# A change to a kernel

A Trainium2 kernel in raw Bass. Each change is traced through the code before it is run; then its result is given, and at the end why.

## The inputs

From the reference program:

~~~python
kernel_name = 'mk_xattn_ffn_d1_seqx_r4_c09d8c'
~~~

The reference program's inputs, by name, type and shape:

~~~text
x: float32 [8, 100, 256]
ctx_1024: float32 [8, 361, 256]
L0_ffn_ln1_g: float32 [256]
L0_ffn_ln1_b: float32 [256]
L0_ffn_attn_w: float32 [256, 256]
L0_ffn_ln2_g: float32 [256]
L0_ffn_ln2_b: float32 [256]
L0_ffn_gate_w: float32 [8, 256]
L0_ffn_gate_proj: float32 [8, 1024, 256]
L0_ffn_up_proj: float32 [8, 1024, 256]
L0_ffn_down_proj: float32 [8, 256, 1024]
~~~

## The kernel

This version passes the check below. Parts that the changes do not touch are left out, as marked.

~~~python
from contextlib import ExitStack
import concourse.bass as bass
from concourse import mybir
# ... lines 4 to 9 stand in the diff
NB = 8
J = 100
NI = 361
H = 256
HC = H // 128
F = 1024
FC = F // 128
NE = 8
BR = 25
KB = 16
CB = 5
NC = 3
CR = CB * BR
LAST = NI - (NC - 1) * CR
W = J + NC * CB - 1
END_K, END_R = (NI - 1) // BR, (NI - 1) % BR
G = 4
# ... lines 27 to 32 stand in the diff
        def sb(name, shape, dt=F32):
            return stack.enter_context(nc.sbuf_tensor(name, shape, dt))
        def sem(name):
            return stack.enter_context(nc.semaphore(name))
# ... lines 37 to 42 stand in the diff
        shared = sb("shared", [128, HC * NB * NC * CR])
        trail = sb("trail", [128, W + 1, 2 * BR + 1], BF16)
        stage = sb("stage", [128, NC, NB, J])
        ctxn = sb("ctxn", [128, NC, NB, H])
        xs = sb("xs", [128, NB, H])
        xn = sb("xn", [128, NB, H])
        xT = sb("xT", [128, HC, NB, J])
        attn_w = sb("attn_w", [128, HC, H])
        gate_w = sb("gate_w", [128, HC, NE])
        ln_w = sb("ln_w", [128, 4, HC])
        ident = sb("ident", [128, 128])
        sel = sb("sel", [NB, NB, CR])
        seed = sb("seed", [128, 2 * BR], BF16)
        first = sb("first", [128, 2])
        bn6 = sb("bn6", [128, NB, 6])
        mv = sb("mv", [128, NB, 2])
        std = sb("std", [128, NB])
        rstd = sb("rstd", [128, NB])
        sq = sb("sq", [128, H])
        aa = sb("aa", [128, NC, NB])
        bb = sb("bb", [128, NB])
        bbT = sb("bbT", [NB, J])
        eps = sb("eps", [128, 1])
        best = sb("best", [128, 2, BR])
        step_in = sb("step_in", [128, 2, 2 * BR], BF16)
        top = sb("top", [128, NB, 8])
        logit = sb("logit", [128, NB, NE])
        topi = sb("topi", [128, NB, 8], U32)
# ... lines 71 to 81 stand in the diff
        assert 2 * NA <= half.shape[1]
# ... lines 83 to 90 stand in the diff
        s_small = sem("small_loaded")
        s_w = [sem(f"expert_loaded{i}") for i in range(RING)]
        s_pool = sem("constants_ready")
        s_v = sem("vector_step")
        s_var = sem("variances_ready")
        s_std = sem("std_ready")
        s_norm = sem("normed_ready")
        s_tr = sem("transposed")
        s_trc = sem("transposed_copied")
        s_bb = sem("column_norms_ready")
        s_aa = sem("row_norms_ready")
        s_bbp = sem("column_norms_turned")
        s_bbT = sem("column_norms_copied")
        s_dot = sem("products_ready")
        s_sqd = sem("squares_ready")
        s_dist = sem("distances_ready")
        s_skew = [sem(f"distances_skewed{c}") for c in range(NC)]
        s_rows = [sem(f"distance_rows_stored{c}") for c in range(NC)]
        s_prow = [sem(f"path_rows_stored{c}") for c in range(NC)]
        s_back = sem("path_steps")
        s_path = sem("path_copied")
        s_unskew = [sem(f"path_staged{c}") for c in range(NC)]
        s_exp = sem("expanded")
        s_x2 = sem("residual_added")
        s_y = sem("second_norm")
        s_z = sem("third_norm")
        s_att = sem("attn_ready")
# ... lines 118 to 123 stand in the diff
        s_silu = sem("silu_ready")
        s_hid = sem("hidden_ready")
# ... lines 126 to 136 stand in the diff
            sp.dma_start(ctxT[:, :, :, 0:NI], ctx_t).then_inc(s_ct, 16)
            for c in range(NC):
                n = CR if c < NC - 1 else LAST
                sp.dma_start(ctxn[0:n, c, :, :], ctx_n[c * CR:c * CR + n, :, :]).then_inc(s_cn, 16)
            sp.dma_start(attn_w[:, :, :], attn_t).then_inc(s_small, 16)
            sp.dma_start(gate_w[:, :, :], gate_t).then_inc(s_small, 16)
            sp.dma_start(ln_w[:, :, :], ln).then_inc(s_small, 16)
            sp.wait_ge(s_pool, 1)
            for c in range(NC):
                sp.wait_ge(s_dist, 2 * (c + 1))
                sp.dma_start(rows_out[c * CR:(c + 1) * CR, :, :], stage[0:CR, c, :, :]).then_inc(s_rows[c], 16)
            for c in range(NC):
                sp.wait_ge(s_rows[c], 16)
                for k in range(c * CB, (c + 1) * CB):
                    sp.dma_start(big[k:128:KB, :, k:k + J],
                                 rows_out[k * BR:(k + 1) * BR, :, :].rearrange("r b j -> b r j")
                                 ).then_inc(s_skew[c], 16)
            def load_expert(e):
                r = weights[:, e % RING, :]
                n = HC * F
                sp.dma_start(r[:, 0:n], gate_proj[e]).then_inc(s_w[e % RING], 16)
                sp.dma_start(r[:, n:2 * n], up_proj[e]).then_inc(s_w[e % RING], 16)
                sp.dma_start(r[:, 2 * n:3 * n], down_proj[e]).then_inc(s_w[e % RING], 16)
            for e in range(RING):
                load_expert(e)
            sp.wait_ge(s_path, NC)
            for k in range(NC * CB):
                sp.dma_start(rows_back[k * BR:(k + 1) * BR, :, :].rearrange("r b j -> b r j"),
                             big[k:128:KB, :, k:k + J]).then_inc(s_prow[k // CB], 16)
# ... lines 166 to 178 stand in the diff
            pool.memset(ident[:, :], 0.0).then_inc(s_pool, 1)
            pool.memset(sel[:, :, :], 1.0).then_inc(s_pool, 1)
            pool.wait_ge(s_pool, 3)
            pool.affine_select(out=ident[:, :], in_=ident[:, :], compare_op=ALU.not_equal, fill=1.0,
                               base=0, pattern=[[-1, 128]], channel_multiplier=1).then_inc(s_pool, 1)
            pool.affine_select(out=sel[:, :, :], in_=sel[:, :, :], compare_op=ALU.is_equal, fill=0.0,
                               base=0, pattern=[[-1, NB], [0, CR]], channel_multiplier=1).then_inc(s_pool, 1)
            pool.memset(ctxT[:, :, :, NI:NC * CR], 0.0).then_inc(s_pool, 1)
            pool.memset(aa[:, :, :], 0.0).then_inc(s_pool, 1)
            pool.memset(eps[:, :], EPS).then_inc(s_pool, 1)
            pool.memset(cost[:, 0, :], BIG).then_inc(s_pool, 1)
# ... lines 190 to 201 stand in the diff
            act.wait_ge(s_pool, POOL_EARLY)
            for c in range(NC):
                n = CR if c < NC - 1 else LAST
                for b in range(NB):
                    if c + b:
                        act.wait_ge(s_aa, c * NB + b)
                    nc.scalar.activation(sq[0:n, :], ctxn[0:n, c, b, :], ACT.Square,
                                         accum_out=aa[0:n, c, b:b + 1]).then_inc(s_aa, 1)
            act.wait_ge(s_var, 1)
            nc.scalar.activation(std[0:J, :], mv[0:J, :, 1], ACT.Sqrt, bias=eps[0:J, :]).then_inc(s_std, 1)
            for b in range(NB):
                act.wait_ge(s_norm, b + 1)
                act.wait_ge(s_aa, NC * NB + b)
                nc.scalar.activation(sq[0:J, :], xn[0:J, b, :], ACT.Square,
                                     accum_out=bb[0:J, b:b + 1]).then_inc(s_aa, 1)
            for c in range(HC):
                for h in range(2):
                    act.wait_ge(s_tr, 2 * c + h + 1)
                    nc.scalar.activation(xT[:, c, G * h:G * h + G, :],
                                         bank[2 * c + h][:, 0:G * J].rearrange("p (b j) -> p b j", b=G),
                                         ACT.Copy, scale=-2.0).then_inc(s_trc, 1)
            for n in range(2 * NC):
                act.wait_ge(s_sqd, G * (n + 1))
                c, h = n // 2, n % 2
                v = stage[0:CR, c, G * h:G * h + G, :]
                nc.scalar.activation(v, v, ACT.Sqrt).then_inc(s_dist, 1)
            for n in range(NC):
                s0, s1 = W * (NC - 1 - n) // NC, W * (NC - n) // NC
                act.wait_ge(s_back, W - s0)
                nc.scalar.activation(big[:, :, s0:s1].rearrange("p r w -> p w r"),
                                     trail[:, s0:s1, 2:2 * BR + 1:2][:, :, ::-1],
                                     ACT.Copy).then_inc(s_path, 1)
            for n in range(3):
                for g in range(2):
                    act.wait_ge(s_var, 2 + 2 * n + g)
                    nc.scalar.activation(std[0:J, G * g:G * g + G], mv[0:J, G * g:G * g + G, 1],
                                         ACT.Sqrt, bias=eps[0:J, :]).then_inc(s_std, 1)
                if n == 1:
                    act.wait_ge(s_small, 48)
                if n >= 1:
                    for b in range(NB):
                        act.wait_ge(s_tr, 4 + (n - 1) * NB + b + 1)
                        if n == 2:
                            act.wait_ge(s_att, NB)
                        for c in range(HC):
                            last = nc.scalar.activation(xT[:, c, b, :], bank[2 + b % 2][:, c * J:(c + 1) * J],
                                                        ACT.Identity, scale=ln_w[:, 2 * n - 2, c:c + 1],
                                                        bias=ln_w[:, 2 * n - 1, c:c + 1])
# ... lines 250 to 273 stand in the diff
            def link(ins):
                done[0] += 1
                ins.then_inc(s_v, 1)
                dve.wait_ge(s_v, done[0])
            def stats(g0, g1):
                for b in range(g0, g1):
                    last = nc.vector.bn_stats(out=bn6[0:J, b, :], in_=xs_of[b])
                link(last)
                for b in range(g0, g1):
                    last = nc.vector.bn_aggr(out=mv[0:J, b, :], in_=bn6[0:J, b, :])
                last.then_inc(s_var, 1)
            dve.wait_ge(s_x, 16)
            xs_of = [xs[0:J, b, :] for b in range(NB)]
            stats(0, NB)
            dve.wait_ge(s_std, 1)
            dve.wait_ge(s_var, 1)
            link(nc.vector.reciprocal(rstd[0:J, :], std[0:J, :]))
            for b in range(NB):
                nc.vector.tensor_scalar(xn[0:J, b, :], xs[0:J, b, :], mv[0:J, b, 0:1], rstd[0:J, b:b + 1],
                                        ALU.subtract, ALU.mult).then_inc(s_norm, 1)
            dve.wait_ge(s_bbp, 1)
            nc.vector.tensor_copy(bbT[:, :], bank[4][0:NB, 0:J]).then_inc(s_bbT, 1)
            dve.wait_ge(s_aa, NC * NB)
            for n in range(2 * NC):
                dve.wait_ge(s_dot, n + 1)
                c, h = n // 2, n % 2
                for b in range(G * h, G * h + G):
                    nc.vector.tensor_scalar(stage[0:CR, c, b, :], bank[D_BANK[n]][0:CR, (b % G) * J:(b % G + 1) * J],
                                            aa[0:CR, c, b:b + 1], 0.0, ALU.add, ALU.max).then_inc(s_sqd, 1)
            dve.wait_ge(s_pool, POOL_EARLY)
            nc.vector.memset(seed[:, :], 0.0)
            nc.vector.tensor_reduce(first[:, 0:1], ident[:, 0:128:KB], AX_X, ALU.add)
            link(nc.vector.tensor_reduce(first[:, 1:2], ident[:, END_K:128:KB], AX_X, ALU.add))
            nc.vector.tensor_scalar(cost[:, 0, 0:1], first[:, 0:1], -BIG, BIG, ALU.mult, ALU.add)
            at = 2 * (BR - 1 - END_R) + 1
            link(nc.vector.tensor_copy(seed[:, at:at + 1], first[:, 1:2]))
            for s in range(W):
                if s % CB == 0 and s // CB < NC:
                    dve.wait_ge(s_skew[s // CB], 16 * CB)
                nc.vector.stream_shuffle(cost[:, s + 1, 0:1], cost[:, s, BR:BR + 1],
                                         [(p & 16) | ((p - 1) & 15) for p in range(32)]).then_inc(s_v, 1)
                nc.vector.tensor_tensor(best[:, s % 2, :], cost[:, s, 0:BR], cost[:, s, 1:BR + 1], ALU.min).then_inc(s_v, 1)
                done[0] += 2
                dve.wait_ge(s_v, done[0])
                link(nc.vector.tensor_tensor_scan(cost[:, s + 1, 1:BR + 1], best[:, s % 2, :], big[:, :, s],
                                                  cost[:, s + 1, 0:1], ALU.min, ALU.add))
            dve.wait_ge(s_pool, POOL_ALL)
            up_c, dg_c, lf_c = cost[:, 1:W + 1, 0:BR], cost[:, 0:W, 0:BR], cost[:, 0:W, 1:BR + 1]
# ... lines 322 to 324 left out
            least = big[:, :, :].rearrange("p r w -> p (r w)").rearrange("p (w r) -> p w r", r=BR)
            link(nc.vector.tensor_tensor(least, up_c, lf_c, ALU.min))
            nc.vector.tensor_tensor(up_o, up_c, lf_c, ALU.is_le)
            link(nc.vector.tensor_tensor(dg_o, dg_c, least, ALU.is_le))
            link(nc.vector.tensor_tensor(up_o, dg_o, up_o, ALU.is_lt))
            link(nc.vector.tensor_tensor(lf_o, dg_o, up_o, ALU.is_equal))
            down = [(p & 16) | min((p & 15) + 1, 15) for p in range(32)]
            for m in (ups, goes):
                link(nc.vector.stream_shuffle(m[:, 0:W - 1, 0, 0], m[:, 1:W, BR, 0], down))
            step0 = step_in[:, 0, :]
            link(nc.vector.tensor_copy(step0, seed[:, :]))
            for s in reversed(range(W)):
                if s < W - 1:
                    nc.vector.stream_shuffle(trail[:, s, 0:1], trail[:, s + 1, 2 * BR:2 * BR + 1], down).then_inc(s_v, 1)
                    t = trail[:, s + 1, 0:2]
                    pair = bass.AP(tensor=t.tensor, offset=t.offset, ap=[list(t.ap[0]), [2, BR], [2, 2]])
                    nc.vector.tensor_tensor(step0.rearrange("p (r t) -> p r t", t=2), pair,
                                            goes[:, s + 1, 0:BR, :], ALU.mult).then_inc(s_v, 1)
                    done[0] += 2
                    dve.wait_ge(s_v, done[0])
                nc.vector.tensor_tensor_scan(trail[:, s, 1:2 * BR + 1],
                                             ups[:, s, 0:BR, :].rearrange("p r t -> p (r t)"), step0,
                                             trail[:, s, 0:1], ALU.mult, ALU.add).then_inc(s_back, 1)
                dve.wait_ge(s_back, W - s)
            for b in range(NB):
                dve.wait_ge(s_exp, b + 1)
                nc.vector.tensor_tensor(xs[0:J, b, :], xs[0:J, b, :], bank[b % 2][0:J, 0:H], ALU.add).then_inc(s_x2, 1)
            srcs = [xs, xn, xn]
            for n in range(3):
                if n == 2:
                    for b in range(NB):
                        dve.wait_ge(s_att, b + 1)
                        dve.wait_ge(s_y, b + 1)
                        nc.vector.tensor_tensor(hs[0:J, b, :], xn[0:J, b, :], bank[4 + b % 2][0:J, 0:H],
                                                ALU.add).then_inc(s_h, 1)
                src = [xs, xn, hs][n]
                dst = [xn, zs, zs][n]
                up = [s_y, s_z, s_t][n]
                got = [s_x2, s_y, s_h][n]
                xs_of = [src[0:J, b, :] for b in range(NB)]
                dve.wait_ge(got, NB)
                if n:
                    dve.wait_ge([None, s_y, s_z][n], NB)
                for g in range(2):
                    stats(G * g, G * g + G)
                    dve.wait_ge(s_std, 2 + 2 * n + g)
                    dve.wait_ge(s_var, 2 + 2 * n + g)
                    link(nc.vector.reciprocal(rstd[0:J, G * g:G * g + G], std[0:J, G * g:G * g + G]))
# ... lines 373 to 383 stand in the diff
                last = nc.vector.max(out=top[0:J, b, :], in_=logit[0:J, b, :])
            link(last)
# ... lines 386 to 416 stand in the diff
            for c in range(HC):
                for h in range(2):
                    for b in range(G * h, G * h + G):
                        pe.wait_ge(s_norm, b + 1)
                        last = nc.tensor.transpose(bank[2 * c + h][:, (b % G) * J:(b % G + 1) * J],
                                                   xn[0:J, b, c * 128:(c + 1) * 128], ident[0:J, 0:J])
                    last.then_inc(s_tr, 1)
            pe.wait_ge(s_aa, NC * NB + NB)
            nc.tensor.transpose(bank[4][0:NB, 0:J], bb[0:J, :], ident[0:J, 0:J]).then_inc(s_bbp, 1)
            pe.wait_ge(s_bbT, 1)
            pe.wait_ge(s_ct, 16)
            pe.wait_ge(s_trc, 4)
            for n in range(2 * NC):
                c, h = n // 2, n % 2
                for b in range(G * h, G * h + G):
                    o = bank[D_BANK[n]][0:CR, (b % G) * J:(b % G + 1) * J]
                    for kc in range(HC):
                        nc.tensor.matmul(o, ctxT[:, kc, b, c * CR:(c + 1) * CR], xT[:, kc, b, :],
                                         start=(kc == 0), stop=False)
                    last = nc.tensor.matmul(o, sel[:, b, :], bbT[:, :], start=False, stop=True)
                last.then_inc(s_dot, 1)
            for c in range(NC):
                pe.wait_ge(s_unskew[c], 16)
            for b in range(NB):
                if b >= 2:
                    pe.wait_ge(s_x2, b - 1)
                for c in range(NC):
                    n = CR if c < NC - 1 else LAST
                    last = nc.tensor.matmul(bank[b % 2][0:J, 0:H], stage[0:n, c, b, :], ctxn[0:n, c, b, :],
                                            start=(c == 0), stop=(c == NC - 1))
                last.then_inc(s_exp, 1)
            def turn(n, src_sem):
                for b in range(NB):
                    pe.wait_ge(src_sem, b + 1)
                    if b >= 2:
                        pe.wait_ge(s_trc, 4 + n * NB + b - 1)
                    for c in range(HC):
                        last = nc.tensor.transpose(bank[2 + b % 2][:, c * J:(c + 1) * J],
                                                   zs[0:J, b, c * 128:(c + 1) * 128], ident[0:J, 0:J])
                    last.then_inc(s_tr, 1)
            turn(0, s_z)
            pe.wait_ge(s_small, 48)
            for b in range(NB):
                pe.wait_ge(s_trc, 4 + b + 1)
                if b >= 2:
                    pe.wait_ge(s_h, b - 1)
                for c in range(HC):
                    last = nc.tensor.matmul(bank[4 + b % 2][0:J, 0:H], xT[:, c, b, :], attn_w[:, c, :],
                                            start=(c == 0), stop=(c == HC - 1))
                last.then_inc(s_att, 1)
            turn(1, s_t)
            for b in range(NB):
                pe.wait_ge(s_trc, 4 + NB + b + 1)
                for c in range(HC):
# ... lines 471 to 519 stand in the diff
    import concourse.bacc as bacc
    from concourse.bass_utils import run_bass_kernel_spmd
    def by_partition(a, axis):
        a = np.moveaxis(np.asarray(a), axis, 0)
        return np.moveaxis(a.reshape((a.shape[0] // 128, 128) + a.shape[1:]), 0, 1)
    ctx = np.asarray(ctx_1024)
    ln = np.stack([np.asarray(v) for v in (L0_ffn_ln1_g, L0_ffn_ln1_b, L0_ffn_ln2_g, L0_ffn_ln2_b)])
    laid = {
        "x": np.asarray(x).transpose(1, 0, 2),
        "ctx_t": by_partition(ctx, 2),
        "ctx_n": ctx.transpose(1, 0, 2),
        "ln": by_partition(ln, 1).transpose(0, 2, 1),
        "attn_t": by_partition(L0_ffn_attn_w, 1),
        "gate_t": by_partition(L0_ffn_gate_w, 1),
        "gate_proj": np.stack([by_partition(w, 1) for w in np.asarray(L0_ffn_gate_proj)]).reshape(NE, 128, HC * F),
        "up_proj": np.stack([by_partition(w, 1) for w in np.asarray(L0_ffn_up_proj)]).reshape(NE, 128, HC * F),
        "down_proj": np.stack([by_partition(w, 1) for w in np.asarray(L0_ffn_down_proj)]).reshape(NE, 128, FC * H),
    }
    nc = bacc.Bacc("TRN2", target_bir_lowering=False, num_devices=1)
    arrays, args = {}, []
# ... lines 540 to 546 stand in the diff
~~~

## The check

Each version is built for the chip and then run in the instruction-level simulator with its race detector on. The run must end, and the outputs must be finite and agree with the reference within bounds. A version can fail by a data race, a semaphore race, a deadlock, NaN or inf, wrong values, a read of memory that it has not written, or a refusal by the build. The simulator fills memory that was never written with NaN and refuses most reads of bytes that still belong to an earlier tile.

## Change 1, to the kernel above

~~~diff
--- before.py
+++ after.py
@@ -4,6 +4,7 @@
 F32 = mybir.dt.float32
 BF16 = mybir.dt.bfloat16
 U32 = mybir.dt.uint32
+I32 = mybir.dt.int32
 ALU = mybir.AluOpType
 ACT = mybir.ActivationFunctionType
 AX_X = mybir.AxisListType.X
@@ -27,6 +28,12 @@
 BIG = 1e30
 EPS = 1e-5
 RING = 3
+TOP = 2
+ST = 128
+NT = (TOP * NB * J + NE * (ST - 1)) // ST
+MT = -(-NB * J // ST)
+ROW = H + 4
+ID, W2, WD, E1 = H, H + 1, H + 2, H + 3
 EW = 3 * HC * F
 def align_and_route(nc, x, ctx_t, ctx_n, ln, attn_t, gate_t, gate_proj, up_proj, down_proj, out):
     with ExitStack() as stack:
@@ -37,6 +44,7 @@
         bank = [stack.enter_context(nc.psum_tensor(f"bank{i}", [128, 512], F32)) for i in range(8)]
         rows_out = nc.dram_tensor("distance_rows", (NC * CR, NB, J), F32, kind="Internal").ap()
         rows_back = nc.dram_tensor("path_rows", (NC * CR, NB, J), F32, kind="Internal").ap()
+        routed = nc.dram_tensor("routed_rows", (NT * ST, ROW), F32, kind="Internal").ap()
         weights = sb("weights", [128, RING, EW])
         big = sb("big", [128, BR, W])
         cost = sb("cost", [128, W + 1, BR + 1])
@@ -71,11 +79,39 @@
         topf = sb("topf", [128, NB, 2])
         tops = sb("tops", [128, NB, 2])
         iota_e = sb("iota_e", [128, NE])
-        comb = sb("comb", [128, NB, NE])
-        comb2 = sb("comb2", [128, NB, NE])
-        act_g = sb("act_g", [128, 2, 512])
-        hid = sb("hid", [128, 2, 512])
-        hidT = sb("hidT", [128, 2, 4, J])
+        picked = sb("picked", [128, TOP, NB, NE])
+        chosen = sb("chosen", [128, NB, NE], BF16)
+        before = sb("before", [128, ST], BF16)
+        ones = sb("ones", [128, 128], BF16)
+        count = sb("count", [128, NE])
+        steps = sb("steps", [128, MT])
+        more = sb("more", [128, NE, MT])
+        tiles = sb("tiles", [128, NE])
+        zero8 = sb("zero8", [128, NE])
+        ends = sb("ends", [128, NE])
+        base = sb("base", [128, NE])
+        place = sb("place", [128, NB, NE])
+        hit = sb("hit", [128, TOP, NB, NE])
+        placef = sb("placef", [128, TOP, NB])
+        slot = sb("slot", [128, TOP, NB], U32)
+        tile_no = sb("tile_no", [128, NT])
+        passed = sb("passed", [128, NT, NE])
+        tile_e = sb("tile_e", [128, NT])
+        wrap = sb("wrap", [128, 2, NT])
+        tile_w = sb("tile_w", [128, NT])
+        table = sb("table", [1, 2, NT], I32)
+        ends_i = sb("ends_i", [1, NE], I32)
+        blank = sb("blank", [128, ROW])
+        slot_w = sb("slot_w", [128, NT])
+        flat = cost[:, :, :].rearrange("p s r -> p (s r)")
+        act_g = flat[:, 0:1024].rearrange("p (q f) -> p q f", q=2)
+        hid = flat[:, 1024:2048].rearrange("p (q f) -> p q f", q=2)
+        row_in = flat[:, 2048:2560].rearrange("p (q h) -> p q h", q=2)
+        flat = big[:, :, :].rearrange("p r w -> p (r w)")
+        hidT = flat[:, 0:1024].rearrange("p (q f s) -> p q f s", q=2, f=4)
+        tT = flat[:, 1024:1536].rearrange("p (q c s) -> p q c s", q=2, c=HC)
+        scaled = flat[:, 1536:2048].rearrange("p (q h) -> p q h", q=2)
+        token = sb("token", [128, 2], U32)
         ctxT = shared[:, :].rearrange("p (c b r) -> p c b r", c=HC, b=NB)
         half = shared[:, :].bitcast(BF16)
         NA = (W + 1) * (BR + 1) * 2
@@ -83,8 +119,10 @@
         ups = half[:, 0:NA].rearrange("p (s r t) -> p s r t", s=W + 1, t=2)
         goes = half[:, NA:2 * NA].rearrange("p (s r t) -> p s r t", s=W + 1, t=2)
         spare = ctxn[:, :, :, :].rearrange("p c b h -> p (c b h)")
-        zs = spare[:, 0:NB * H].rearrange("p (b h) -> p b h", b=NB)
-        hs = spare[:, NB * H:2 * NB * H].rearrange("p (b h) -> p b h", b=NB)
+        zs = spare[:, 0:NB * ROW].rearrange("p (b h) -> p b h", b=NB)
+        hs = spare[:, NB * ROW:NB * (ROW + H)].rearrange("p (b h) -> p b h", b=NB)
+        rows = shared[:, 0:NT * ROW].rearrange("p (t h) -> p t h", t=NT)
+        wflat = weights[:, :, :].rearrange("p r n -> p (r n)")
         s_x = sem("x_loaded")
         s_ct = sem("ctx_t_loaded")
         s_cn = sem("ctx_n_loaded")
@@ -118,6 +156,7 @@
         s_h = sem("h_ready")
         s_t = sem("t_ready")
         s_log = sem("logits_ready")
+        s_sum = sem("x_plus_h_ready")
         s_dif = sem("gate_difference")
         s_sig = sem("gate_weights")
         s_gu = sem("gate_up_ready")
@@ -126,11 +165,25 @@
         s_ht = sem("hidden_turned")
         s_htc = sem("hidden_copied")
         s_down = sem("down_ready")
-        s_acc = sem("expert_added")
-        s_out = sem("stored")
+        s_o = sem("tile_scaled")
+        s_rin = sem("tile_rows_copied")
+        s_in = sem("tile_inputs_ready")
+        s_in_t = sem("tile_inputs_turned")
+        s_ready = sem("experts_ready")
+        s_blank = sem("routed_rows_cleared")
+        s_rank = sem("ranks_ready")
+        s_pick = sem("choices_for_ranks")
+        s_slot = sem("slots_ready")
+        s_table = sem("tables_ready")
+        s_scat = sem("rows_routed")
+        s_load = [sem(f"routed_rows_loaded{i}") for i in range(NT // 4)]
+        s_tiles = sem("tiles_on_chip")
+        s_init = sem("output_started")
+        s_added = sem("tile_added")
         block = stack.enter_context(nc.Block())
+        POOL_EARLY = 11
+        POOL_ALL = POOL_EARLY + 11
         D_BANK = [5, 6, 7, 0, 1, 2]
-        ITEMS = [(e, b) for e in range(NE) for b in range(NB)]
         @block.sync
         def _(sp):
             sp.dma_start(xs[0:J, :, :], x).then_inc(s_x, 16)
@@ -166,13 +219,26 @@
             for c in range(NC):
                 sp.wait_ge(s_prow[c], 16 * CB)
                 sp.dma_start(stage[0:CR, c, :, :], rows_back[c * CR:(c + 1) * CR, :, :]).then_inc(s_unskew[c], 16)
+            for e in range(RING):
+                sp.wait_ge(s_w[e], 48)
+                sp.sem_inc(s_ready, 1)
+            sp.wait_ge(s_sum, 1)
+            sp.dma_start(out[0:NB * J, :].rearrange("(b j) h -> j b h", b=NB), xs[0:J, :, :]).then_inc(s_init, 16)
+            sp.wait_ge(s_scat, 16 * TOP * NB)
+            for i in range(NT // 4):
+                sp.dma_start(rows[:, 4 * i:4 * i + 4, :],
+                             routed[4 * i * ST:4 * (i + 1) * ST, :].rearrange("(t p) h -> p t h", p=ST)
+                             ).then_inc(s_load[i], 16)
+            for i in range(NT // 4):
+                sp.wait_ge(s_load[i], 16)
+                sp.sem_inc(s_tiles, 4)
+            sp.wait_ge(s_table, 1)
             for e in range(RING, NE):
-                sp.wait_ge(s_down, NB * (e - RING + 1))
+                last_tile = sp.value_load(ends_i[0:1, e - RING:e - RING + 1], min_val=0, max_val=NT)
+                sp.wait_ge(s_down, last_tile * 2)
                 load_expert(e)
-            for b in range(NB):
-                sp.wait_ge(s_acc, NB * (NE - 1) + b + 1)
-                sp.dma_start(out[:, b, :], xs[0:J, b, :]).then_inc(s_out, 16)
-            sp.wait_ge(s_out, 16 * NB)
+                sp.wait_ge(s_w[e % RING], 48 * (e // RING + 1))
+                sp.sem_inc(s_ready, 1)
         @block.gpsimd
         def _(pool):
             pool.memset(big[:, :, :], BIG).then_inc(s_pool, 1)
@@ -190,12 +256,49 @@
             pool.memset(trail[:, :, :], 0.0).then_inc(s_pool, 1)
             pool.iota(iota_e[:, :], pattern=[[1, NE]], base=0, channel_multiplier=0,
                       allow_small_or_imprecise_dtypes=True).then_inc(s_pool, 1)
+            pool.iota(steps[:, :], pattern=[[ST, MT]], base=0, channel_multiplier=0,
+                      allow_small_or_imprecise_dtypes=True).then_inc(s_pool, 1)
+            pool.iota(tile_no[:, :], pattern=[[1, NT]], base=0, channel_multiplier=0,
+                      allow_small_or_imprecise_dtypes=True).then_inc(s_pool, 1)
+            pool.memset(zero8[:, :], 0.0).then_inc(s_pool, 1)
+            pool.memset(ones[:, :], 1.0).then_inc(s_pool, 1)
+            pool.memset(before[:, :], 1.0).then_inc(s_pool, 1)
+            pool.memset(blank[:, :], 0.0).then_inc(s_pool, 1)
+            pool.wait_ge(s_pool, POOL_EARLY + 6)
+            pool.affine_select(out=before[:, :], in_=before[:, :], compare_op=ALU.is_gt, fill=0.0,
+                               base=0, pattern=[[1, ST]], channel_multiplier=-1).then_inc(s_pool, 1)
+            pool.iota(blank[:, ID:ID + 1], pattern=[[0, 1]], base=NB * J, channel_multiplier=1,
+                      allow_small_or_imprecise_dtypes=True).then_inc(s_pool, 1)
+            pool.wait_ge(s_pool, POOL_EARLY + 8)
+            for t in range(NT):
+                pool.dma_start(routed[t * ST:(t + 1) * ST, :], blank[:, :]).then_inc(s_blank, 16)
             pool.wait_ge(s_dot, 6)
             pool.memset(ups[:, :, :, 0], 0.0).then_inc(s_pool, 1)
             pool.memset(ups[:, :, :, 1], 1.0).then_inc(s_pool, 1)
             pool.memset(goes[:, :, :, :], 0.0).then_inc(s_pool, 1)
-        POOL_EARLY = 11
-        POOL_ALL = POOL_EARLY + 3
+            pool.wait_ge(s_exp, NB)
+            pool.iota(zs[:, :, ID], pattern=[[J, NB]], base=0, channel_multiplier=1,
+                      allow_small_or_imprecise_dtypes=True).then_inc(s_pool, 1)
+            pool.wait_ge(s_pool, POOL_ALL + 1)
+            pool.wait_ge(s_blank, 16 * NT)
+            pool.wait_ge(s_slot, 1)
+            for b in range(NB):
+                for k in range(TOP):
+                    pool.indirect_dma_start(routed[:, :], bass.IndirectOffsetOnAxis(ap=slot[0:J, k, b:b + 1], axis=0),
+                                            zs[0:J, b, :], None).then_inc(s_scat, 16)
+            def add_tile(t, p):
+                pool.wait_ge(s_o, t + 1)
+                if not (isinstance(t, int) and t == 0):
+                    pool.wait_ge(s_added, 16 * t)
+                pool.indirect_dma_start(out[:, :], bass.IndirectOffsetOnAxis(ap=token[:, p:p + 1], axis=0),
+                                        scaled[:, p, :], None, compute_op=ALU.add).then_inc(s_added, 16)
+            pool.wait_ge(s_init, 16)
+            add_tile(0, 0)
+            with pool.Fori(0, (NT - 2) // 2) as i:
+                add_tile(2 * i + 1, 1)
+                add_tile(2 * i + 2, 0)
+            add_tile(NT - 1, 1)
+            pool.wait_ge(s_added, 16 * NT)
         @block.scalar
         def _(act):
             act.wait_ge(s_cn, 16 * NC)
@@ -250,24 +353,38 @@
                         last.then_inc(s_trc, 1)
             act.wait_ge(s_dif, 1)
             nc.scalar.activation(tops[0:J, :, :], tops[0:J, :, :], ACT.Sigmoid).then_inc(s_sig, 1)
-            for n in range(2 * len(ITEMS)):
-                q = n % 2
+            def silu(n, q):
                 act.wait_ge(s_gu, n + 1)
-                if n >= 2:
+                if not isinstance(n, int) or n >= 2:
                     act.wait_ge(s_hid, n - 1)
-                nc.scalar.activation(act_g[0:J, q, :], bank[q][0:J, :], ACT.Silu).then_inc(s_silu, 1)
-                if n >= 1:
-                    m = n - 1
-                    act.wait_ge(s_ht, m + 1)
-                    if m >= 2:
-                        act.wait_ge(s_down, (m - 2) // 2 + 1)
-                    nc.scalar.activation(hidT[:, m % 2, :, :], bank[4 + m % 2][:, 0:4 * J].rearrange("p (f j) -> p f j", f=4),
-                                         ACT.Copy).then_inc(s_htc, 1)
-            m = 2 * len(ITEMS) - 1
-            act.wait_ge(s_ht, m + 1)
-            act.wait_ge(s_down, (m - 2) // 2 + 1)
-            nc.scalar.activation(hidT[:, m % 2, :, :], bank[4 + m % 2][:, 0:4 * J].rearrange("p (f j) -> p f j", f=4),
-                                 ACT.Copy).then_inc(s_htc, 1)
+                nc.scalar.activation(act_g[:, q, :], bank[q][:, :], ACT.Silu).then_inc(s_silu, 1)
+            def copy_hidden(n, q):
+                act.wait_ge(s_ht, n + 1)
+                if not isinstance(n, int) or n >= 2:
+                    act.wait_ge(s_down, n - 1)
+                nc.scalar.activation(hidT[:, q, :, :], bank[4 + q][:, :].rearrange("p (f j) -> p f j", f=4),
+                                     ACT.Copy).then_inc(s_htc, 1)
+            def row_copy(t, p):
+                act.wait_ge(s_tiles, t + 1)
+                if not isinstance(t, int) or t >= 2:
+                    act.wait_ge(s_in_t, t - 1)
+                nc.scalar.activation(row_in[:, p, :], rows[:, bass.ds(t, 1), 0:H].rearrange("p a h -> p (a h)"),
+                                     ACT.Copy).then_inc(s_rin, 1)
+            def tile(t, p):
+                row_copy(t + 1, 1 - p)
+                silu(2 * t + 1, 1)
+                copy_hidden(2 * t, 0)
+                silu(2 * t + 2, 0)
+                copy_hidden(2 * t + 1, 1)
+            row_copy(0, 0)
+            silu(0, 0)
+            tile(0, 0)
+            with act.Fori(0, (NT - 2) // 2) as i:
+                tile(2 * i + 1, 1)
+                tile(2 * i + 2, 0)
+            silu(2 * NT - 1, 1)
+            copy_hidden(2 * NT - 2, 0)
+            copy_hidden(2 * NT - 1, 1)
         @block.vector
         def _(dve):
             done = [0]
@@ -373,11 +490,11 @@
                     for b in range(G * g, G * g + G):
                         if n == 2:
                             dve.wait_ge(s_tr, 4 + b + 1)
-                        nc.vector.tensor_scalar(dst[0:J, b, :], src[0:J, b, :], mv[0:J, b, 0:1], rstd[0:J, b:b + 1],
+                        nc.vector.tensor_scalar(dst[0:J, b, 0:H], src[0:J, b, :], mv[0:J, b, 0:1], rstd[0:J, b:b + 1],
                                                 ALU.subtract, ALU.mult).then_inc(up, 1)
             for b in range(NB):
                 last = nc.vector.tensor_tensor(xs[0:J, b, :], xs[0:J, b, :], hs[0:J, b, :], ALU.add)
-            link(last)
+            last.then_inc(s_sum, 1)
             dve.wait_ge(s_log, NB)
             link(nc.vector.tensor_copy(logit[0:J, :, :], bank[6][0:J, 0:NB * NE].rearrange("p (b e) -> p b e", b=NB)))
             for b in range(NB):
@@ -386,31 +503,87 @@
             for b in range(NB):
                 nc.vector.max_index(out=topi[0:J, b, :], in_max=top[0:J, b, :], in_values=logit[0:J, b, :])
             nc.vector.tensor_tensor(tops[0:J, :, 0], top[0:J, :, 0], top[0:J, :, 1], ALU.subtract)
-            link(nc.vector.tensor_tensor(tops[0:J, :, 1], top[0:J, :, 1], top[0:J, :, 0], ALU.subtract))
+            nc.vector.tensor_tensor(tops[0:J, :, 1], top[0:J, :, 1], top[0:J, :, 0], ALU.subtract).then_inc(s_dif, 1)
+            dve.wait_ge(s_dif, 1)
             link(nc.vector.tensor_copy(topf[0:J, :, :], topi[0:J, :, 0:2]))
-            dve.sem_inc(s_dif, 1)
+            for k in range(TOP):
+                last = nc.vector.tensor_tensor(picked[0:J, k, :, :], iota_e[0:J, :].unsqueeze(1).to_broadcast([J, NB, NE]),
+                                               topf[0:J, :, k:k + 1].to_broadcast([J, NB, NE]), ALU.is_equal)
+            link(last)
+            nc.vector.tensor_tensor(chosen[0:J, :, :], picked[0:J, 0, :, :], picked[0:J, 1, :, :],
+                                    ALU.add).then_inc(s_pick, 1)
+            nc.vector.tensor_copy(zs[0:J, :, E1], topf[0:J, :, 0])
             dve.wait_ge(s_sig, 1)
-            for b in range(NB):
-                nc.vector.tensor_scalar(comb[0:J, b, :], iota_e[0:J, :], topf[0:J, b, 0:1], tops[0:J, b, 0:1],
-                                        ALU.is_equal, ALU.mult)
-                last = nc.vector.tensor_scalar(comb2[0:J, b, :], iota_e[0:J, :], topf[0:J, b, 1:2], tops[0:J, b, 1:2],
-                                               ALU.is_equal, ALU.mult)
+            nc.vector.tensor_copy(zs[0:J, :, W2], tops[0:J, :, 1])
+            nc.vector.tensor_tensor(zs[0:J, :, WD], tops[0:J, :, 0], tops[0:J, :, 1], ALU.subtract)
+            dve.wait_ge(s_rank, 1)
+            link(nc.vector.tensor_copy(count[:, :], bank[7][:, NB * NE:NB * NE + NE]))
+            link(nc.vector.tensor_tensor(more[:, :, :], count[:, :].unsqueeze(2).to_broadcast([128, NE, MT]),
+                                         steps[:, :].unsqueeze(1).to_broadcast([128, NE, MT]), ALU.is_gt))
+            link(nc.vector.tensor_reduce(tiles[:, :], more[:, :, :], AX_X, ALU.add))
+            link(nc.vector.tensor_tensor_scan(ends[:, :], tiles[:, :], zero8[:, :], 0.0, ALU.add, ALU.add))
+            link(nc.vector.tensor_tensor(base[:, :], ends[:, :], tiles[:, :], ALU.subtract))
+            link(nc.vector.tensor_scalar(base[:, :], base[:, :], float(ST), None, ALU.mult))
+            link(nc.vector.tensor_tensor(place[0:J, :, :], bank[7][0:J, 0:NB * NE].rearrange("p (b e) -> p b e", b=NB),
+                                         base[0:J, :].unsqueeze(1).to_broadcast([J, NB, NE]), ALU.add))
+            for k in range(TOP):
+                last = nc.vector.tensor_tensor(hit[0:J, k, :, :], picked[0:J, k, :, :], place[0:J, :, :], ALU.mult)
             link(last)
-            link(nc.vector.tensor_tensor(comb[0:J, :, :], comb[0:J, :, :], comb2[0:J, :, :], ALU.add))
-            for n in range(2 * len(ITEMS)):
-                q = n % 2
+            link(nc.vector.tensor_reduce(placef[0:J, :, :], hit[0:J, :, :, :], AX_X, ALU.add))
+            nc.vector.tensor_copy(slot[0:J, :, :], placef[0:J, :, :]).then_inc(s_slot, 1)
+            link(nc.vector.tensor_tensor(passed[:, :, :], ends[:, :].unsqueeze(1).to_broadcast([128, NT, NE]),
+                                         tile_no[:, :].unsqueeze(2).to_broadcast([128, NT, NE]), ALU.is_le))
+            link(nc.vector.tensor_reduce(tile_e[:, :], passed[:, :, :], AX_X, ALU.add))
+            link(nc.vector.tensor_scalar(tile_e[:, :], tile_e[:, :], float(NE - 1), None, ALU.min))
+            nc.vector.tensor_scalar(wrap[:, 0, :], tile_e[:, :], float(RING), -float(RING), ALU.is_ge, ALU.mult)
+            link(nc.vector.tensor_scalar(wrap[:, 1, :], tile_e[:, :], float(2 * RING), -float(RING), ALU.is_ge, ALU.mult))
+            link(nc.vector.tensor_tensor(wrap[:, 0, :], wrap[:, 0, :], wrap[:, 1, :], ALU.add))
+            link(nc.vector.tensor_tensor(tile_w[:, :], wrap[:, 0, :], tile_e[:, :], ALU.add))
+            nc.vector.tensor_scalar(table[:, 1, :], tile_w[0:1, :], float(EW), None, ALU.mult)
+            nc.vector.tensor_copy(table[:, 0, :], tile_e[0:1, :])
+            nc.vector.tensor_copy(ends_i[:, :], ends[0:1, :]).then_inc(s_table, 1)
+            def inputs(t, p):
+                dve.wait_ge(s_in_t, t + 1)
+                if not isinstance(t, int) or t >= 2:
+                    dve.wait_ge(s_gu, 2 * t - 2)
+                for c in range(HC):
+                    last = nc.vector.tensor_scalar(tT[:, p, c, :], bank[7][:, (2 * p + c) * ST:(2 * p + c + 1) * ST],
+                                                   ln_w[:, 2, c:c + 1], ln_w[:, 3, c:c + 1], ALU.mult, ALU.add)
+                last.then_inc(s_in, 1)
+            def hidden(n, q):
                 dve.wait_ge(s_silu, n + 1)
-                if n >= 2:
+                if not isinstance(n, int) or n >= 2:
                     dve.wait_ge(s_ht, n - 1)
-                nc.vector.tensor_tensor(hid[0:J, q, :], act_g[0:J, q, :], bank[2 + q][0:J, :], ALU.mult).then_inc(s_hid, 1)
-                if q == 1 and n >= 3 or n == 2 * len(ITEMS) - 1:
-                    for m in ([n // 2 - 1] if n < 2 * len(ITEMS) - 1 else [n // 2 - 1, n // 2]):
-                        e, b = ITEMS[m]
-                        dve.wait_ge(s_down, m + 1)
-                        if e:
-                            dve.wait_ge(s_acc, NB * (e - 1) + b + 1)
-                        nc.vector.scalar_tensor_tensor(xs[0:J, b, :], bank[6 + m % 2][0:J, 0:H], comb[0:J, b, e:e + 1],
-                                                       xs[0:J, b, :], ALU.mult, ALU.add).then_inc(s_acc, 1)
+                nc.vector.tensor_tensor(hid[:, q, :], act_g[:, q, :], bank[2 + q][:, :], ALU.mult).then_inc(s_hid, 1)
+            def scale(t, p):
+                dve.wait_ge(s_down, 2 * t + 2)
+                if not isinstance(t, int) or t >= 2:
+                    dve.wait_ge(s_added, 16 * (t - 1))
+                nc.vector.tensor_copy(token[:, p:p + 1], rows[:, bass.ds(t, 1), ID])
+                nc.vector.tensor_scalar(scaled[:, p, :], bank[6][:, p * H:(p + 1) * H], slot_w[:, bass.ds(t, 1)], None,
+                                        ALU.mult).then_inc(s_o, 1)
+            inputs(0, 0)
+            hidden(0, 0)
+            hidden(1, 1)
+            inputs(1, 1)
+            hidden(2, 0)
+            dve.wait_ge(s_tiles, NT)
+            link(nc.vector.tensor_tensor(slot_w[:, :], rows[:, :, E1], tile_e[:, :], ALU.is_equal))
+            link(nc.vector.tensor_tensor(slot_w[:, :], rows[:, :, WD], slot_w[:, :], ALU.mult))
+            link(nc.vector.tensor_tensor(slot_w[:, :], rows[:, :, W2], slot_w[:, :], ALU.add))
+            def tile(t, p):
+                hidden(2 * t + 1, 1)
+                inputs(t + 1, 1 - p)
+                scale(t - 1, 1 - p)
+                hidden(2 * t + 2, 0)
+            tile(1, 1)
+            tile(2, 0)
+            with dve.Fori(1, (NT - 2) // 2) as i:
+                tile(2 * i + 1, 1)
+                tile(2 * i + 2, 0)
+            hidden(2 * NT - 1, 1)
+            scale(NT - 2, 0)
+            scale(NT - 1, 1)
         @block.tensor
         def _(pe):
             pe.wait_ge(s_pool, POOL_EARLY)
@@ -471,49 +644,79 @@
                     last = nc.tensor.matmul(bank[6][0:J, b * NE:(b + 1) * NE], xT[:, c, b, :], gate_w[:, c, :],
                                             start=(c == 0), stop=(c == HC - 1))
                 last.then_inc(s_log, 1)
-            def gate_up(n):
-                q = n % 2
-                e, b = ITEMS[n // 2]
-                if b == 0 and q == 0:
-                    pe.wait_ge(s_w[e % RING], 48 * (e // RING + 1))
-                if n >= 2:
+            pe.wait_ge(s_pick, 1)
+            chosen_f = chosen[0:J, :, :].rearrange("p b e -> p (b e)")
+            nc.tensor.matmul(bank[7][0:J, 0:NB * NE], before[0:J, 0:J], chosen_f, start=True, stop=False)
+            for d in range(1, NB):
+                nc.tensor.matmul(bank[7][0:J, d * NE:NB * NE], ones[0:J, 0:J], chosen_f[:, 0:(NB - d) * NE],
+                                 start=False, stop=(d == NB - 1))
+            for b in range(NB):
+                last = nc.tensor.matmul(bank[7][:, NB * NE:NB * NE + NE], ones[0:J, :], chosen_f[:, b * NE:(b + 1) * NE],
+                                        start=(b == 0), stop=(b == NB - 1))
+            last.then_inc(s_rank, 1)
+            pe.wait_ge(s_table, 1)
+            def expert(t):
+                return pe.value_load(table[0:1, 0, bass.ds(t, 1)], min_val=0, max_val=NE - 1)
+            def place_of(t):
+                return pe.value_load(table[0:1, 1, bass.ds(t, 1)], min_val=0, max_val=(RING - 1) * EW)
+            def turn_in(t, p):
+                pe.wait_ge(s_rin, t + 1)
+                if not isinstance(t, int) or t >= 2:
+                    pe.wait_ge(s_in, t - 1)
+                for c in range(HC):
+                    last = nc.tensor.transpose(bank[7][:, (2 * p + c) * ST:(2 * p + c + 1) * ST],
+                                               row_in[:, p, c * 128:(c + 1) * 128],
+                                               ident[:, :])
+                last.then_inc(s_in_t, 1)
+            def gate_up(n, q, p, at):
+                if not isinstance(n, int) or n >= 2:
                     pe.wait_ge(s_hid, n - 1)
                 for k in range(2):
                     for c in range(HC):
-                        o = k * HC * F + c * F + q * 512
-                        last = nc.tensor.matmul(bank[2 * k + q][0:J, :], xT[:, c, b, :],
-                                                weights[:, e % RING, o:o + 512],
+                        nc_o = (k * HC + c) * F + q * 512
+                        last = nc.tensor.matmul(bank[2 * k + q][:, :], tT[:, p, c, :], wflat[:, bass.ds(at + nc_o, 512)],
                                                 start=(c == 0), stop=(c == HC - 1))
                 last.then_inc(s_gu, 1)
-            def turn_down(n):
-                q = n % 2
-                m = n // 2
-                e, b = ITEMS[m]
+            def first_half(t, p):
+                pe.wait_ge(s_ready, expert(t) + 1)
+                pe.wait_ge(s_in, t + 1)
+                gate_up(2 * t, 0, p, place_of(t))
+            def turn_hidden(n, q):
                 pe.wait_ge(s_hid, n + 1)
-                if n >= 2:
+                if not isinstance(n, int) or n >= 2:
                     pe.wait_ge(s_htc, n - 1)
                 for f in range(4):
-                    last = nc.tensor.transpose(bank[4 + q][:, f * J:(f + 1) * J], hid[0:J, q, f * 128:(f + 1) * 128],
-                                               ident[0:J, 0:J])
+                    last = nc.tensor.transpose(bank[4 + q][:, f * ST:(f + 1) * ST], hid[:, q, f * 128:(f + 1) * 128],
+                                               ident[:, :])
                 last.then_inc(s_ht, 1)
+            def down(n, q, t, p, at):
                 pe.wait_ge(s_htc, n + 1)
-                if q == 0:
-                    if m >= 2:
-                        pe.wait_ge(s_acc, m - 1)
-                    if m == 0:
-                        pe.wait_ge(s_dif, 1)
+                if q == 0 and (not isinstance(t, int) or t >= 2):
+                    pe.wait_ge(s_o, t - 1)
                 for f in range(4):
                     o = 2 * HC * F + (4 * q + f) * H
-                    last = nc.tensor.matmul(bank[6 + m % 2][0:J, 0:H], hidT[:, q, f, :],
-                                            weights[:, e % RING, o:o + H],
-                                            start=(q == 0 and f == 0), stop=(q == 1 and f == 3))
-                if q == 1:
-                    last.then_inc(s_down, 1)
-            gate_up(0)
-            for n in range(1, 2 * len(ITEMS)):
-                gate_up(n)
-                turn_down(n - 1)
-            turn_down(2 * len(ITEMS) - 1)
+                    last = nc.tensor.matmul(bank[6][:, p * H:(p + 1) * H], hidT[:, q, f, :],
+                                            wflat[:, bass.ds(at + o, H)], start=(q == 0 and f == 0), stop=(q == 1 and f == 3))
+                last.then_inc(s_down, 1)
+            def tile(t, p):
+                here = place_of(t)
+                gate_up(2 * t + 1, 1, p, here)
+                turn_hidden(2 * t, 0)
+                if not isinstance(t, int) or t:
+                    down(2 * t - 1, 1, t - 1, 1 - p, place_of(t - 1))
+                if not isinstance(t, int) or t < NT - 1:
+                    turn_in(t + 1, 1 - p)
+                    first_half(t + 1, 1 - p)
+                turn_hidden(2 * t + 1, 1)
+                down(2 * t, 0, t, p, here)
+            turn_in(0, 0)
+            first_half(0, 0)
+            tile(0, 0)
+            with pe.Fori(0, (NT - 2) // 2) as i:
+                tile(2 * i + 1, 1)
+                tile(2 * i + 2, 0)
+            tile(NT - 1, 1)
+            down(2 * NT - 1, 1, NT - 1, 1, place_of(NT - 1))
 def kernel(x, ctx_1024, L0_ffn_ln1_g, L0_ffn_ln1_b, L0_ffn_attn_w, L0_ffn_ln2_g, L0_ffn_ln2_b,
            L0_ffn_gate_w, L0_ffn_gate_proj, L0_ffn_up_proj, L0_ffn_down_proj):
     import numpy as np
@@ -540,7 +743,7 @@
     for name, a in laid.items():
         arrays[name] = np.ascontiguousarray(a)
         args.append(nc.dram_tensor(name, a.shape, mybir.dt.from_np(a.dtype), kind="ExternalInput").ap())
-    args.append(nc.dram_tensor("out", (J, NB, H), F32, kind="ExternalOutput").ap())
+    args.append(nc.dram_tensor("out", (NB * J + ST, H), F32, kind="ExternalOutput").ap())
     align_and_route(nc, *args)
     got = run_bass_kernel_spmd(nc, [arrays], core_ids=[0]).results[0]["out"]
-    return np.ascontiguousarray(got.transpose(1, 0, 2))
+    return np.ascontiguousarray(got[0:NB * J].reshape(NB, J, H))
~~~

### Trace

1. Hunks in order.
- `I32`; `TOP=2`, `ST=128`, `NT=(1600+1016)//128=20`, `MT=7`, `ROW=260`.
- DRAM `routed` (2560×260).
- `comb`, `comb2`, `act_g`, `hid`, `hidT` replaced by small tiles; `act_g`/`hid`/`row_in` alias `cost`, `hidT`/`tT`/`scaled` alias `big`.
- `zs` widened to 260, `hs` moved, `rows` aliases `shared`.
- New semaphores; `POOL_ALL` becomes 22.
- SP: `s_ready`, initial `out` store, `rows` loads, expert reloads through `ends_i`.
- Pool: constants, `blank` stores, scatter, accumulating `add_tile`.
- ACT: `row_copy`, `silu`, `copy_hidden`.
- DVE: `s_sum`, `s_dif`, routing tables, `inputs`, `hidden`, `scale`.
- PE: rank matmuls in `bank[7]`, tile loop on banks 0 to 7.
- `out` becomes 928×256.

2. Sizes. `cost` holds 115·26=2990 ≥ 2560, `big` 25·114=2850 ≥ 2048, `shared` 6000 ≥ 5200, `ctxn` 6144 ≥ 8·516=4128. The removed tiles (about 12 KB) outweigh the new ones (under 5 KB). Every alias fits.

3. `s_pool`. After 11: `steps`, `tile_no`, `zero8`, `ones`, `before`, `blank` give 17 = `POOL_EARLY + 6`; the select and iota give 19 = `POOL_EARLY + 8`; three memsets give 22; the `zs` ID iota gives 23 = `POOL_ALL + 1`. That iota follows `pool.wait_ge(s_exp, NB)`, the last PE read of `ctxn`. The counts agree.

4. Rank matmuls. The first has `start=True` on columns 0:64, and seven accumulate. The count group's `start=(b == 0)` on columns 64:72 then clears the bank's bits but not data, after the first group has finished. DVE reads after `s_rank`. Its last `bank[7]` read (`place`) is linked and precedes `s_table`, which PE awaits before `turn_in(0, 0)`.

5. `bank[7]` in the tile loop. PE writes columns `(2*p+c)*ST`, DVE reads them in `inputs`. The Trainium skill, page "PSUM — Partial Sum Buffer", states that two engines on one bank and quadrant collide even on disjoint columns. Can `turn_in(t+1)` overlap `inputs(t)`? Its own wait `s_in ≥ t` covers only `inputs(t-1)`, but `first_half(t)` earlier in PE's stream waits `s_in ≥ t + 1`. Conversely `inputs(t+1)` waits `s_in_t ≥ t+2`, and `turn_in(t+2)` comes after `first_half(t+1)`. Checked for t=0, 9, 18: this bank is serialized.

6. `bank[6]`, the accesses. Before, `bank[6 + m % 2]` gave each parity its own bank. Now both halves share one:
- PE: `matmul(bank[6][:, p * H:(p + 1) * H], ...)` in `down`, all 128 partitions.
- DVE: `tensor_scalar(scaled[:, p, :], bank[6][:, p * H:(p + 1) * H], ...)` in `scale`.
`s_down` rises once per `down`. PE order: `down(0)` t=0 (1); tile 1: `down(1)` t=0 (2), `turn_in(2)`, `first_half(2)`, `turn_hidden(3)`, `down(2)` t=1 p=1 (3); tile 2: `gate_up(5)`, `turn_hidden(4)`, `down(3)` t=1 (4).

7. Does `scale(0, 0)` overlap `down(2)`? DVE's `tile(1, 1)` runs `hidden(3)`, `inputs(2)`, `scale(0, 0)`, `hidden(4)`. `scale(0, 0)` waits `s_down ≥ 2`, then reads columns 0:256. `down(2, 0, 1, 1)` writes columns 256:512. Its waits:
- `s_htc ≥ 3`: `copy_hidden(2)` on ACT, after `silu(3)`, gated by `s_ht ≥ 3` and `s_down ≥ 1`.
- The `s_o` wait is skipped for t=1 (there `t` is `2*i+1`, the wait is `s_o ≥ 0`, which is trivially met).
- Earlier PE waits: `first_half(2)` needs `s_in ≥ 3` (`inputs(2)`), `turn_hidden(3)` needs `s_hid ≥ 4` (`hidden(3)`) and `s_htc ≥ 2`.
Both DVE events come before `scale(0, 0)` in DVE's stream. So once `inputs(2)` completes, DVE starts `scale(0, 0)` while PE runs `gate_up(4)`, `turn_hidden(3)` and `down(2)` with no dependence on it. In the other direction `scale(0)` needs only `s_down ≥ 2`. No line orders the two.

8. Middle and last trips. For t=10, `down(20, 0, 10, 0)` waits `s_o ≥ 9`, that is `scale(8)`, the same half; `scale(9)` on the other half waits `s_down ≥ 20` and is unordered with it. For t=19, `down(38)` waits `s_o ≥ 18` (`scale(17)`) and is unordered with `scale(18, 0)`. `down(2t+1)` is covered inside the loop, since `turn_hidden(2t+2)` waits `s_hid ≥ 2t+3`, after `scale(t-1)`; the closing `down(39)` has no such wait against `scale(18, 0)`. The missing order is structural, on every tile: a PE write and a DVE read of one bank, all four quadrants.

9. Accumulation in `bank[6]`. Group t opens at `down(2t)` and closes at `down(2t+1)`, before `down(2t+2)` clears the bits. The sums themselves are sound, and the logit read of `bank[6]` is linked long before `s_table`.

10. Other banks. Banks 0/1: `gate_up(n)` waits `s_hid ≥ n-1`, which follows `silu(n-2)`. Banks 2/3: the same wait. Banks 4/5: `turn_hidden` waits `s_htc ≥ n-1`. `hidT[q]`: `copy_hidden(n)` waits `s_down ≥ n-1`, the reader `down(n-2)`. Each has its line.

11. Earlier DVE handovers. `zs[..., E1]`, `W2`, `WD` carry no increment of their own; linked instructions follow them before `s_slot`, and the Trainium skill, page "PSUM — Partial Sum Buffer", gives VectorE a strict FIFO queue, which says nothing explicit on write completion. Likewise `table[:, 1, :]` and `table[:, 0, :]` rest on the `s_table` increment of the later `ends_i` copy, and `token` on `s_o`. The passing code uses `last.then_inc` for batches too, but that alone settles nothing; if flagged, these are also data races. `max_index` to the `topf` copy is held by `dve.wait_ge(s_dif, 1)` in the same manner.

12. DMA side. The scatter waits `s_blank ≥ 320` and `s_slot`; SP waits `s_scat ≥ 256`, the full count, before loading `rows`. Slots are unique ranks plus base. `add_tile(t)` waits `s_added ≥ 16t`, so one accumulate is in flight; DVE's `s_added ≥ 16(t-1)` frees `scaled[p]` and `token[p]`. Blank IDs 800+p are unique within a tile. Rows 800 to 927 of `out` are never initialised, yet the accumulate reads them, first at the earliest padded tile; they are sliced off on return. This comes after `scale(0)` and may show as NaN or an unwritten read.

13. Expert ring. `s_ready` reaches 3, `load_expert(3)` waits `s_down ≥ 2·ends[0]`. `first_half(t+1)` precedes `down(2t)` on PE: if tile t+1 needs expert e+3 while tile t is expert e, the waits would cycle, but that needs two empty experts among 1600 picks. Trailing tiles clip to expert 7 and need `s_ready ≥ 8`, reached after `ends[4]`. No hang for ordinary data.

14. Build. `value_load`, `Fori`, register waits, `bass.ds` offsets on `rows`, `slot_w` and `wflat`, and fp32 to int32 copies are new; the Trainium skill does not say whether the builder accepts these forms, so a refusal stays possible but unshown.

15. Weighing. The printed lines show an unordered PE write and DVE read of `bank[6]` from `scale(0, 0)` against `down(2)` onward, present on every schedule. The uninitialised tail of `out` is met later, and a build refusal has no printed line behind it. The expected first failure is a PSUM bank conflict on `bank[6]`.

Verdict before the run: it fails with a data race (chance of passing: 17 in 100).

### Result

The version failed with a data race.

~~~text
PsumBankConflict: PSUM bank conflict (core 0): PE WRITE(bank6) and the earlier DVE READ(bank6) both use PSUM bank 6, partitions 0-31, and nothing orders them: the earlier instruction is DVE instruction #909 and engine PE is only synchronized with DVE instructions through #907.
Prior Instruction I-2137 : DVE TensorScalarPtr out=[dt.float32@big_set+1536:[[2850, 128], [1, 256]]] in=[dt.float32@bank6_set:[[512, 128], [1, 256]], dt.float32@slot_w_set:[[20, 128], [1, 1]]] op0=AluOpType.mult reverse0=False op1=AluOpType.bypass reverse1=False apply_transpose=False is_tensor_scalar_addr=False is_scalar_tensor_tensor=False is_tensor_tensor_scan=False negate_second_output=False  update:S[tile_scaled]++1
Current Instruction I-2919 :  PE Matmult out=[dt.float32@bank6_set+256:[[512, 128], [1, 256]]] in=[dt.float32@weights_set:R[PE_tmp_2917][[18432, 128], [1, 256]], dt.float32@big_set:[[2850, 128], [1, 128]]] start_tensor_calc=True stop_tensor_calc=False tile_size=(128, 128) tile_position=(0, 0) 
Prior Instruction Traceback:
  File 
~~~

## Trying a fix

Steps 6 to 8 found this. DVE #909 reading bank6 is `scale(0, 0)`; the PE write at `bank6_set+256` is `down(2, 0, 1, 1)`, and PE knows DVE only through #907. `down` must await `scale(t - 1)`, so `s_o` needs `t`, including `t` = 1.

~~~diff
--- before.py
+++ after.py
@@ -692,6 +692,6 @@
             def down(n, q, t, p, at):
                 pe.wait_ge(s_htc, n + 1)
-                if q == 0 and (not isinstance(t, int) or t >= 2):
-                    pe.wait_ge(s_o, t - 1)
+                if q == 0 and (not isinstance(t, int) or t >= 1):
+                    pe.wait_ge(s_o, t)
                 for f in range(4):
                     o = 2 * HC * F + (4 * q + f) * H
~~~

`scale(t - 1)` needs `s_down` at `2 * t`, met by `down(2 * t - 1)` earlier on PE, and its other waits also lead back to earlier work, so no cycle forms. The closing tile is covered too. The main risk is step 12: the first padded tile accumulates onto rows 800 to 927 of `out`, which nothing has written, and that read may now be refused. A pass is somewhat likelier than not. Chance of passing: 62 in 100.

The patched version passed the check.

The run confirms that `pe.wait_ge(s_o, t)` from `t >= 1` removes the conflict and lets the whole loop end; the patched version was not run on a chip. The patch cures the fault and keeps both column halves. It gives up the overlap of `down(2 * t)` with `scale(t - 1)`, which one shared bank cannot allow. The refusal feared in the forecast did not come: the check accepts the accumulate onto rows 800 to 927.

## Why change 1 failed

The rule comes from the message and from the Trainium skill, page "PSUM — Partial Sum Buffer": two engines on one bank and quadrant collide even on disjoint columns. The passing kernel used `bank[6 + m % 2]`, one bank per parity, so its two-back `s_acc` wait sufficed. In the other direction `scale(t)` already waits for `s_down >= 2 * t + 2`, so each tile's write and read now alternate. On a chip an overlap would raise the collision error and could corrupt the read (not run).

The trace in hindsight. Steps 6 and 7 decided it, naming the same bank and the empty `s_o` wait; step 8 extended it to every tile from `t` = 1 on. Step 7 first says that the wait is skipped for `t` = 1, which is false: inside the loop `t` is no Python integer, so the wait is issued, with a count of 0, as its parenthesis says.

Step 12 holds in that the accumulate touches rows of `out` that nothing initialised: 2560 slots hold 1600 picks, so padded slots occur in every run. The patched version does not initialise those rows either and passes, so the check accepts this; the rows are sliced off on return.

The run settles step 14: the build accepted the new forms. The patched version also keeps every unlinked write of step 11, so the check accepts those; that settles nothing about the chip.

To carry over. When a double buffer is moved from two PSUM banks into two column halves of one bank, check that each PE write is ordered, directly or through other waits, after the read of the immediately preceding tile, not only the one two back: the bank and quadrant, not the address, is what must be ordered.
